# A change to a kernel

A Trainium2 kernel in Tile for eight cores. Each change is traced through the code before it is run; then its result is given, and at the end why.

## The inputs

From the reference program:

~~~python
kernel_name = 'mk_audio_tower_d1_tok_audfeat512_r4_913191'
~~~

The reference program's inputs, by name, type and shape, before any split over the cores:

~~~text
x: bfloat16 [16, 32, 750]
L0_tok_W_ve: bfloat16 [128, 32]
L0_tok_b_ve: bfloat16 [128]
L0_tok_W_lin: bfloat16 [128, 128]
L0_tok_b_lin: bfloat16 [128]
L0_attn_wq: bfloat16 [128, 128]
L0_attn_bq: bfloat16 [128]
L0_attn_wk: bfloat16 [128, 128]
L0_attn_bk: bfloat16 [128]
L0_attn_wv: bfloat16 [128, 128]
L0_attn_bv: bfloat16 [128]
L0_attn_wg: bfloat16 [128, 128]
L0_attn_bg: bfloat16 [128]
L0_ffn_Wr: bfloat16 [128, 8]
L0_ffn_W1: bfloat16 [8, 128, 512]
L0_ffn_b1: bfloat16 [8, 512]
L0_ffn_W2: bfloat16 [8, 512, 128]
L0_ffn_b2: bfloat16 [8, 128]
~~~

## The kernel

This version passes the check below. Parts that the changes do not touch are left out, as marked.

~~~python
import numpy as np
import ml_dtypes
import concourse.bass as bass
from concourse import mybir
from concourse.libnrt import PhysicalAddress, logical_to_physical_core_id
from concourse.kernels.custom_comms.operand import get_peer_info
from concourse.kernels.custom_comms.mesh import tile_mesh_allgather_device, tile_mesh_alltoall_device
F32 = mybir.dt.float32
BF = mybir.dt.bfloat16
A = mybir.ActivationFunctionType
OP = mybir.AluOpType
X = mybir.AxisListType.X
GROUPS = [list(range(8))]
NB, T, E, H = 2, 750, 128, 8
C = 125
NCH = 6
NT = 12
CAP = 1024
SLOT = 64
def input_shard_spec():
    return {"x": (("core_a", "core_b", "hbm"), None, None)}
LIM = 11.5
GRID = [0.3, 0.9, 1.15, 1.35, 1.55, 1.85, 2.4]
COARSE, FINE = 1, 5
def _search_consts():
    e = np.array([-LIM] + GRID + [LIM])
    w = np.diff(e)
    steps = [(j + 1) * 8.0 ** -(k + 1) for k in range(COARSE + FINE) for j in range(7)]
    row = np.concatenate([GRID, w[:7], [-LIM], w[1:] - w[:-1], [w[0]], [CAP - 0.5] * 4, [2 * CAP - 1 - 8 * NT * C] * 3, [CAP - 0.5] * 7, steps])
    return np.tile(row, (128, 1)).astype(np.float32)
def _consts():
# ... lines 32 to 55 stand in the diff
    v, s, p, g = nc.vector, nc.scalar, nc.tensor, nc.gpsimd
    fc, bc_, qtab_np, vtab_np = _consts()
    d_fc = nc.inline_tensor(fc, name="c_f32")
    d_bc = nc.inline_tensor(bc_, name="c_bf16")
    sc_np = _search_consts()
# ... lines 61 to 294 stand in the diff
        nrm = le[:, 0, NT:NT + 1]
        lo = ct([128, 1], F32, "lo")
        wid = ct([128, 1], F32, "wid")
        th = ct([128, 7], F32, "th")
        nth = ct([128, 7], F32, "nth")
        nlo = ct([128, 1], F32, "nlo")
        cnt = ct([128, 7], BF, "cnt")
        pas = ct([128, 8], F32, "pas")
        pas2 = ct([128, 8], F32, "pas2")
        num = ct([128, 1], F32, "num")
        gs = ct([128, 16], F32, "gs")
        jst = ct([128, COARSE + FINE, 7], F32, "jst")
        res = ct([128, 2, 4], F32, "res")
        allr = ct([128, 2, 8, 4], F32, "allr")
        v.memset(res[:], 0.0)
        v.memset(pas[:], 1.0)
        cvec = sc[:, 23:30]
        P = ct([128, NT, 4, SLOT, 2], BF, "P")
        Pw = ct([128, NT, 4, SLOT, 2], BF, "Pw")
        PT = ct([128, 4, NT, C], BF, "PT")
        XT = ct([128, 8, 4, SLOT], BF, "XT")
        YT = ct([128, 4, 4, SLOT, 2], BF, "YT")
        Y = ct([128, 4, 4, 128], BF, "Y")
        ob = ct([128, 4, 384], BF, "ob")
        v.memset(ob[:], 0.0)
        wt = ct([128, 8, NT], F32, "wt")
        mk = ct([128, 8, NT], F32, "mk")
        mkb = ct([128, 8, 4, 3], BF, "mkb")
        cmb = ct([128, 8, 4, 3], BF, "cmb")
        wb = ct([128, NT, 8], BF, "wb")
        posm = ct([128, NT, 8], F32, "posm")
        posb = ct([128, NT, 8], BF, "posb")
        cmx = ct([128, 1], F32, "cmx")
        cmi = ct([128, 1], mybir.dt.int32, "cmi")
        with tc.psum_pool(name="pf", bufs=1) as pp, tc.sbuf_pool(name="hp", bufs=2) as hp:
            pq = pp.tile([128, 512], F32, name="pq")
            def count(k, plan):
                for jj, c in enumerate(plan):
                  scr = hp.tile([128, 8, NT], BF, name="scr" + c)
                  with nc.allow_low_precision(reason="integers up to 96 are exact in bfloat16"):
                    if c == "s":
                        s.activation(scr[:C], lev, A.Sign, bias=nth[:C, jj:jj + 1], accum_out=cnt[:C, jj:jj + 1])
                    else:
                        (v if c == "v" else g).tensor_scalar(scr[:C], lev, th[:C, jj:jj + 1], None, OP.is_ge, OP.add, accum_out=cnt[:C, jj:jj + 1])
                pc = pq[:, 8 * (k % 2):8 * (k % 2) + 7]
                p.matmul(pc, lhsT=oneb2[:C], rhs=cnt[:C], start=True, stop=True, skip_group_check=True)
                return pc
            def uniform(k, plan):
                v.tensor_scalar(th[:], jst[:, k], lo[:], None, OP.add)
                if "s" in plan:
                    v.tensor_scalar(nth[:, 4:7], th[:, 4:7], -1.0, None, OP.mult)
                pc = count(k, plan)
                v.scalar_tensor_tensor(pas2[:, 0:7], pc, 1.0, sc[:, 23:30] if "s" in plan else sc[:, 30:37], OP.mult, OP.is_ge, accum_out=num[:])
                v.scalar_tensor_tensor(lo[:], num[:], jst[:, k, 0:1], lo[:], OP.mult, OP.add)
            v.tensor_scalar(th[:], sc[:, 0:7], nrm, None, OP.mult)
            v.tensor_scalar(gs[:], sc[:, 7:23], nrm, None, OP.mult)
            v.tensor_scalar(nth[:], th[:], -1.0, None, OP.mult)
            pc = count(1, "vvvvsss")
            mx1 = ct([128, 1], F32, "mx1")
            m2 = ct([1, 1], F32, "m2")
            nm = ct([128, 1], F32, "nm")
            ex = ct([128, 8, NT], F32, "ex")
            es = ct([128, 1], F32, "es")
            v.tensor_reduce(mx1[:C], lev, mybir.AxisListType.XY, OP.max)
            p.transpose(pq[0:1, 256:256 + C], mx1[:C, :], identf[:C, :C])
            v.tensor_tensor(pas[:, 0:7], pc, cvec, OP.is_ge)
            v.scalar_tensor_tensor(pas2[:], pas[:], 1.0, gs[:, 8:16], OP.mult, OP.mult, accum_out=wid[:])
            v.scalar_tensor_tensor(pas2[:], pas[:], 1.0, gs[:, 0:8], OP.mult, OP.mult, accum_out=lo[:])
            v.tensor_scalar(jst[:].rearrange("p k j -> p (k j)"), sc[:, 37:], wid[:], None, OP.mult)
            for k in range(COARSE):
                uniform(k, "vvvvsss")
            v.tensor_reduce(m2[:], pq[0:1, 256:256 + C], X, OP.max)
            p.matmul(pq[:, 400:401], lhsT=onesf[0:1, :], rhs=m2[:], start=True, stop=True, skip_group_check=True)
            v.tensor_copy(res[:, 0, 1:2], pq[:, 400:401])
            v.tensor_scalar(nm[:], res[:, 0, 1:2], -1.0, None, OP.mult)
            s.activation(ex[:C], lev, A.Exp, bias=nm[:C], accum_out=es[:C])
            p.matmul(pq[:, 402:403], lhsT=onesf[:C, :], rhs=es[:C], start=True, stop=True, skip_group_check=True)
            v.reciprocal(res[:, 0, 2:3], pq[:, 402:403])
            v.tensor_copy(res[:, 0, 0:1], lo[:])
            tile_mesh_allgather_device(tc, allr[:, 0], res[:, 0], "R p f -> S p R f", replica_groups=GROUPS)
            v.tensor_tensor(wt[:C], lgl, allr[:C, 0, :, 1:2].to_broadcast([C, 8, NT]), OP.subtract)
            s.activation(wt[:C], wt[:C], A.Exp)
            v.tensor_tensor(wt[:C], wt[:C], allr[:C, 0, :, 2:3].to_broadcast([C, 8, NT]), OP.mult)
            v.memset(cmb[:C, :, :, 0:1], 0.0)
            mkv = mkb[:C].rearrange("p e g i -> p e (g i)")
            v.tensor_tensor(mkv, lgl, allr[:C, 0, :, 0:1].to_broadcast([C, 8, NT]), OP.is_ge)
            v.tensor_copy(cmb[:C, :, :, 1:2], mkb[:C, :, :, 0:1])
            v.tensor_tensor(cmb[:C, :, :, 2:3], mkb[:C, :, :, 0:1], mkb[:C, :, :, 1:2], OP.add)
            pos = pq[:, 128:224]
            p.matmul(pos[:C], lhsT=incl[:C], rhs=mkb[:C].rearrange("p e g i -> p (e g i)"), start=True, stop=False, skip_group_check=True)
            p.matmul(pos[:C], lhsT=oneb[:C], rhs=cmb[:C].rearrange("p e g i -> p (e g i)"), start=False, stop=True, skip_group_check=True)
            v.tensor_tensor(posb[:C].rearrange("p t e -> p e t"), pos[:C].rearrange("p (e t) -> p e t", e=8), mkv, OP.mult)
            def pairs(x, t):
                return x[:C, t, :].rearrange("p (j o e) -> p j o e", o=1, e=2).to_broadcast([C, 4, SLOT, 2])
            def gather():
                for gr in range(4):
                    pg = pp.tile([128, 512], F32, name="pg", bufs=3)
                    for i in range(3):
                        t = gr * 3 + i
                        v.tensor_tensor(P[:C, t], iota[:C].rearrange("p (o c e) -> p o c e", o=1, e=2).to_broadcast([C, 4, SLOT, 2]),
                                        pairs(posb, t), OP.is_equal)
                        p.matmul(pg[:], lhsT=xf[:C, t, :], rhs=P[:C, t].rearrange("p j c e -> p (j c e)"), start=(i == 0), stop=(i == 2))
                    s.copy(XT[:, :, gr, :].rearrange("p (j e) c -> p j e c", e=2), pg[:].rearrange("p (j c e) -> p j e c", j=4, e=2))
            def experts():
                for e in range(8):
                    hh = hp.tile([128, 4, 256], BF, name="hh")
                    xe = XT[:, e].rearrange("p g c -> p (g c)")
                    for k in range(4):
                        pu = pp.tile([128, 256], F32, name="pu", bufs=3)
                        p.matmul(pu[:], lhsT=w1[:, e, k * 128:(k + 1) * 128], rhs=xe, start=True, stop=True)
                        s.activation(hh[:, k, :], pu[:], A.Gelu, bias=b1f[:, e, k:k + 1])
                    py = pp.tile([128, 256], F32, name="py")
                    for k in range(4):
                        p.matmul(py[:], lhsT=w2[:, e, k, :], rhs=hh[:, k, :], start=(k == 0), stop=(k == 3))
                    j = e // 2
                    yt = v.tensor_scalar(YT[:, j, :, :, e % 2], py[:].rearrange("p (g c) -> p g c", g=4), b2f[:, e:e + 1], None, OP.add)
                    if e >= 3:
                        tc.add_manual_dep(yt.ins, wb_ins.ins.name, mybir.DependencyInfo(mybir.DependencyClass.NoSync, mybir.DependencyReason.DATA),
                                          reason="weights before the later experts")
                    if e % 2:
                        pyt = pp.tile([128, 512], F32, name="pg", bufs=3)[:].bitcast(BF).rearrange("p (g d) -> p g d", d=128)
                        for gr in range(4):
                            p.transpose(pyt[:, gr, :], YT[:, j, gr].rearrange("p c e -> p (c e)"), identb)
                        v.tensor_copy(Y[:, :, j, :], pyt[:, 0:4])
            def spread():
                for t in range(NT):
                    en = g if t % 2 else v
                    en.tensor_tensor(Pw[:C, t], P[:C, t], pairs(wb, t), OP.mult)
                    ppt = pp.tile([128, 512], F32, name="pg", bufs=3)[:].bitcast(BF).rearrange("p (g d) -> p g d", d=128)
                    for j in range(4):
                        p.transpose(ppt[:, j, :C], Pw[:C, t, j].rearrange("p c e -> p (c e)"), identb[:C, :C])
                    v.tensor_copy(PT[:, :, t, :], ppt[:, 0:4, :C])
            def combine(first):
                for gr in range(4):
                    po = pp.tile([128, 512], F32, name="pg", bufs=3)
                    for jj in range(3):
                        o = po[:C, 128 * jj:128 * jj + 128]
                        if first:
                            p.matmul(o, lhsT=h2T[:, 3 * gr:3 * gr + 3, :].rearrange("p t c -> p (t c)")[:, jj::3], rhs=identb,
                                     start=True, stop=False, skip_group_check=True)
                        for j in range(4):
                            p.matmul(o, lhsT=PT[:, j, 3 * gr:3 * gr + 3, :].rearrange("p t c -> p (t c)")[:, jj::3], rhs=Y[:, gr, j, :],
                                     start=(j == 0 and not first), stop=(j == 3), skip_group_check=True)
                    if first:
                        v.tensor_copy(ob[:C, gr, :], po[:C, 0:384])
                    else:
                        v.tensor_tensor(ob[:C, gr, :], ob[:C, gr, :], po[:C, 0:384], OP.add)
# ... lines 442 to 444 left out
            tile_mesh_allgather_device(tc, allr[:, 1], res[:, 1], "R p f -> S p R f", replica_groups=GROUPS)
            v.tensor_tensor(mk[:C], lgl, allr[:C, 1, :, 0:1].to_broadcast([C, 8, NT]), OP.is_ge)
            wb_ins = v.tensor_tensor(wb[:C].rearrange("p t e -> p e t"), wt[:C], mk[:C], OP.mult)
# ... lines 448 to 467 left out
~~~

## The check

Each version is built for the chip and then run in the instruction-level simulator with its race detector on. The run must end, and the outputs must be finite and agree with the reference within bounds. A version can fail by a data race, a semaphore race, a deadlock, NaN or inf, wrong values, a read of memory that it has not written, or a refusal by the build. The simulator fills memory that was never written with NaN and refuses most reads of bytes that still belong to an earlier tile. Tile gives a tile its slot at its first write; tiles of one tag take their slots in the order in which the code first writes them, while other ready work may be reordered; a deadlock over slots is found when the kernel is built. The race detector takes semaphore waits and drains, with what follows from them, as order. Queue order serves between TensorE's matmuls and transposes, except in the row-tile case below; on another engine it does not order a compute instruction's write after an earlier compute instruction's read, whatever the distance. It also counts as data races, when nothing orders them, two engines on one PSUM bank and 32-partition quadrant, reads included; two matmuls from different row tiles of one tiling mode into one bank and quadrant; and two Pool instructions in which different Q7 cores both read or both write the same 16 partitions, the cores being counted from each operand's start partition. A wait on an engine's compute instruction covers its earlier compute instructions. Most reads of SBUF or PSUM bytes last written under another tensor's name are refused, padding included.

## Change 1, to the kernel above

~~~diff
--- before.py
+++ after.py
@@ -32,24 +32,26 @@
     gam = 1.0 - 2.0 ** (-5.0 - np.arange(H, dtype=np.float64))
     t = np.arange(T)
     hd = np.repeat(np.arange(H), 16)
-    g = gam[hd]
-    q = 0.25 * g[:, None] ** (-t[None, :].astype(np.float64))
-    qt = np.zeros((128, 2, T))
-    qt[hd % 2 == 0, 0] = q[hd % 2 == 0]
-    qt[hd % 2 == 1, 1] = q[hd % 2 == 1]
+    ga = gam[hd]
+    qt = 0.25 * ga[:, None] ** (-t[None, :].astype(np.float64))
     vt = np.zeros((128, NCH, 128))
     for n in range(NCH):
-        vt[:C, n] = g[None, :] ** (n * C + np.arange(C)[:, None])
+        vt[:C, n] = ga[None, :] ** (n * C + np.arange(C)[:, None])
     eye = np.eye(128)
-    cen = eye - 1.0 / 128
-    bm = (hd[:, None] == hd[None, :]).astype(np.float64)
-    f = np.concatenate([eye, cen, bm], axis=1).astype(np.float32)
+    u = np.full(128, 128.0 ** -0.5)
+    w = u - eye[127]
+    rot = eye - 2.0 * np.outer(w, w) / (w @ w)
+    rot0 = rot.copy()
+    rot0[127] = 0.0
+    f = np.concatenate([eye, rot0.T, rot], axis=1).astype(np.float32)
     mask = np.zeros((128, C))
     mask[:C] = (np.arange(C)[:, None] >= np.arange(C)[None, :])
     incl = (np.arange(128)[:, None] <= np.arange(C)[None, :])
     iota = np.tile(np.repeat(np.arange(1, SLOT + 1), 2), (128, 1))
-    b = np.concatenate([eye, np.full((128, 128), 1.0 / 128), mask, incl, np.ones((128, C)), iota], axis=1).astype(ml_dtypes.bfloat16)
-    return f, b, qt.reshape(128, -1).astype(np.float32), vt.reshape(128, -1).astype(np.float32)
+    bm = (hd[:, None] == hd[None, :]).astype(np.float64)
+    eo = np.stack([hd % 2 == 0, hd % 2 == 1], axis=1)
+    b = np.concatenate([eye, np.full((128, 128), 1.0 / 128), mask, incl, np.ones((128, 128)), iota, bm, eo], axis=1)
+    return f, b.astype(ml_dtypes.bfloat16), qt.astype(np.float32), vt.reshape(128, -1).astype(np.float32)
 def kernel(tc, ins, outs):
     nc = tc.nc
     out = outs[0]
@@ -61,234 +63,253 @@
     d_sc = nc.inline_tensor(sc_np, name="c_sc")
     d_qt = nc.inline_tensor(qtab_np, name="c_qt")
     d_vt = nc.inline_tensor(vtab_np, name="c_vt")
+    d_one = nc.inline_tensor(np.ones((1, NB * T), ml_dtypes.bfloat16), name="c_one")
     with tc.sbuf_pool(name="cst", bufs=1) as cp, tc.sbuf_pool(name="wk", bufs=2) as wp:
         def ct(shape, dt, name):
             return cp.tile(shape, dt, name=name)
         xs = ct([64, T], BF, "xs")
         nc.sync.dma_start(out=xs[:], in_=ins["x"].rearrange("b c t -> (b c) t"))
-        cb = ct([128, 381 + 2 * C + 2 * SLOT], BF, "cb")
+        cb = ct([128, bc_.shape[1]], BF, "cb")
         nc.scalar.dma_start(out=cb[:], in_=d_bc[:, :])
+        wn = ct([128, 5, 128], BF, "wn")
+        names = ["L0_tok_W_lin", "L0_attn_wq", "L0_attn_wk", "L0_attn_wv", "L0_attn_wg"]
+        nc.sync.dma_start(out=wn[:, 0, :], in_=ins[names[0]][:, :])
         cf = ct([128, 384], F32, "cf")
         nc.scalar.dma_start(out=cf[:], in_=d_fc[:, :])
-        wn = ct([128, 5, 128], BF, "wn")
-        for i, k in enumerate(["L0_tok_W_lin", "L0_attn_wq", "L0_attn_wk", "L0_attn_wv", "L0_attn_wg"]):
-            nc.sync.dma_start(out=wn[:, i, :], in_=ins[k][:, :])
         wve = ct([128, 32], BF, "wve")
         nc.sync.dma_start(out=wve[:], in_=ins["L0_tok_W_ve"][:, :])
-        cols = ct([128, 4], BF, "cols")
-        for i, k in enumerate(["L0_tok_b_ve", "L0_tok_b_lin", "L0_attn_bq", "L0_attn_bk"]):
-            nc.sync.dma_start(out=cols[:, i:i + 1], in_=ins[k].rearrange("(p o) -> p o", o=1))
+        cols = ct([128, 2], BF, "cols")
+        for i, k in enumerate(["L0_tok_b_ve", "L0_tok_b_lin"]):
+            nc.gpsimd.dma_start(out=cols[:, i:i + 1], in_=ins[k].rearrange("(p o) -> p o", o=1))
+        for i in range(1, 5):
+            (nc.sync if i < 4 else nc.scalar).dma_start(out=wn[:, i, :], in_=ins[names[i]][:, :])
+        wT = ct([128, 4, 128], BF, "wT")
+        for i, k in enumerate(["L0_attn_bq", "L0_attn_bk", "L0_attn_bv", "L0_attn_bg"]):
+            nc.gpsimd.dma_start(out=wT[127:128, i, :], in_=ins[k].rearrange("(o p) -> o p", o=1))
+        xn = ct([128, 2, T], BF, "xn")
+        nc.gpsimd.dma_start(out=xn[127:128].rearrange("p b t -> p (b t)"), in_=d_one[:, :])
+        qtab = ct([128, T], F32, "qtab")
+        nc.scalar.dma_start(out=qtab[:], in_=d_qt[:, :])
+        vtab = ct([128, NCH, 128], F32, "vtab")
+        nc.sync.dma_start(out=vtab[:].rearrange("p a t -> p (a t)"), in_=d_vt[:, :])
         wr = ct([128, 8], BF, "wr")
-        nc.sync.dma_start(out=wr[:], in_=ins["L0_ffn_Wr"][:, :])
-        brow = ct([1, 384], BF, "brow")
-        for i, k in enumerate(["L0_attn_bk", "L0_attn_bv", "L0_attn_bg"]):
-            nc.sync.dma_start(out=brow[:, i * 128:(i + 1) * 128], in_=ins[k].rearrange("(o p) -> o p", o=1))
+        nc.gpsimd.dma_start(out=wr[:], in_=ins["L0_ffn_Wr"][:, :])
+        rows = ct([40, 128], BF, "rows")
+        nc.gpsimd.dma_start(out=rows[0:32], in_=ins["L0_ffn_b1"].rearrange("e (k p) -> (e k) p", p=128))
+        nc.gpsimd.dma_start(out=rows[32:40], in_=ins["L0_ffn_b2"][:, :])
         sc = ct([128, sc_np.shape[1]], F32, "sc")
         nc.gpsimd.dma_start(out=sc[:], in_=d_sc[:, :])
-        qtab = ct([128, 2, T], F32, "qtab")
-        nc.scalar.dma_start(out=qtab[:].rearrange("p a t -> p (a t)"), in_=d_qt[:, :])
-        vtab = ct([128, NCH, 128], F32, "vtab")
-        nc.scalar.dma_start(out=vtab[:].rearrange("p a t -> p (a t)"), in_=d_vt[:, :])
         w1 = ct([128, 8, 512], BF, "w1")
         w2 = ct([128, 8, 4, 128], BF, "w2")
-        for e in range(8):
-            nc.scalar.dma_start(out=w1[:, e, :], in_=ins["L0_ffn_W1"][e])
-        for e in range(8):
-            nc.scalar.dma_start(out=w2[:, e, :, :], in_=ins["L0_ffn_W2"][e].rearrange("(k p) d -> p k d", p=128))
-        b1b = ct([128, 8, 4], BF, "b1b")
-        for e in range(8):
-            nc.gpsimd.dma_start(out=b1b[:, e, :], in_=ins["L0_ffn_b1"][e].rearrange("(k p) -> p k", p=128))
-        b2b = ct([128, 8], BF, "b2b")
-        nc.gpsimd.dma_start(out=b2b[:], in_=ins["L0_ffn_b2"].rearrange("e d -> d e"))
+        nc.sync.dma_start(out=w1[:], in_=ins["L0_ffn_W1"].rearrange("e d f -> d e f"))
+        for e in range(0, 8, 4):
+            nc.sync.dma_start(out=w2[:, e:e + 4].rearrange("p e k d -> p (e k) d"),
+                              in_=ins["L0_ffn_W2"][e:e + 4].rearrange("e (k p) d -> p (e k) d", p=128))
         every = ct([128, 8, 4, 384], BF, "every")
         g.memset(every[:].rearrange("p r g d -> p (r g d)").bitcast(F32), 0.0)
         identb = cb[:, 0:128]
         onesm = cb[:, 128:256]
-        tri = cb[:, 256:381]
-        incl = cb[:, 381:381 + C]
-        oneb2 = ct([128, 128], BF, "oneb2")
-        g.memset(oneb2[:], 1.0)
-        oneb = cb[:, 381 + C:381 + 2 * C]
-        iota = cb[:, 381 + 2 * C:381 + 2 * C + 2 * SLOT]
+        o = 256
+        tri = cb[:, o:o + C]
+        incl = cb[:, o + C:o + 2 * C]
+        o += 2 * C
+        oneb2 = cb[:, o:o + 128]
+        oneb = cb[:, o:o + C]
+        iota = cb[:, o + 128:o + 256]
+        bmb = cb[:, o + 256:o + 384]
+        eob = cb[:, o + 384:o + 386]
         identf = cf[:, 0:128]
-        cenf = cf[:, 128:256]
-        bmf = cf[:, 256:384]
-        ones1 = ct([1, 128], BF, "ones1")
-        v.memset(ones1[:], 1.0)
+        rotf = cf[:, 256:384]
+        d = ct([64, T], F32, "d")
+        nine = ct([64, T], F32, "nine")
+        ini = ct([64, 1], F32, "ini")
+        sf = ct([64, T], F32, "sf")
+        sb = ct([64, T], F32, "sb")
+        sm = ct([65, T], F32, "sm")
+        smb = ct([65, T], BF, "smb")
+        v.memset(nine[:], 0.9)
+        v.memset(d[:, 0:1], 0.0)
+        g.memset(sm[64:65, :], 1.0)
+        g.memset(smb[64:65, :], 1.0)
+        hh2 = slice(T // 2, T), slice(0, T // 2)
+        v.tensor_tensor(d[:, 1:T], xs[:, 1:T], xs[:, 0:T - 1], OP.subtract)
+        v.tensor_scalar(ini[:], d[:, T - 1:T], 10.0, None, OP.mult)
+        v.tensor_tensor_scan(sf[:], nine[:], d[:], 0.0, OP.mult, OP.add)
+        v.tensor_tensor_scan(sb[:, 375:][:, ::-1], nine[:, 375:], d[:, 375:][:, ::-1], ini[:], OP.mult, OP.add)
+        v.tensor_tensor(smb[0:64, 375:], sf[:, 375:], sb[:, 375:], OP.add)
+        v.tensor_tensor_scan(sb[:, :375][:, ::-1], nine[:, :375], d[:, :375][:, ::-1], sb[:, 375:376], OP.mult, OP.add)
+        v.tensor_tensor(smb[0:64, :375], sf[:, :375], sb[:, :375], OP.add)
+        g.tensor_tensor(sm[0:64, 375:], sf[:, 375:], sb[:, 375:], OP.add)
+        g.tensor_tensor(sm[0:64, :375], sf[:, :375], sb[:, :375], OP.add)
         wvef = ct([128, 2, 65], F32, "wvef")
         blf = ct([128, 65], F32, "blf")
-        v.memset(wvef[:], 0.0)
-        v.memset(blf[:], 0.0)
+        g.memset(wvef[:], 0.0)
+        g.memset(blf[:], 0.0)
         for b in range(2):
-            v.tensor_scalar(wvef[:, b, 32 * b:32 * b + 32], wve[:], 0.05, None, OP.mult)
-            v.tensor_copy(wvef[:, b, 64:65], cols[:, 0:1])
-        v.tensor_copy(blf[:, 64:65], cols[:, 1:2])
-        bqk = ct([128, 2], F32, "bqk")
-        v.tensor_copy(bqk[:], cols[:, 2:4])
+            s.mul(wvef[:, b, 32 * b:32 * b + 32], wve[:], 0.05)
+            s.copy(wvef[:, b, 64:65], cols[:, 0:1])
+        s.copy(blf[:, 64:65], cols[:, 1:2])
+        wlinf = ct([128, 128], F32, "wlinf")
+        s.copy(wlinf[:], wn[:, 0, :])
+        wlt = ct([128, 256], F32, "wlt")
+        w2b = ct([65, 2, 128], F32, "w2b")
+        w2n = ct([65, 2, 128], BF, "w2n")
+        wnT = ct([128, 512], F32, "wnT")
+        wrc = ct([128, 8], F32, "wrc")
+        wr9 = ct([128, 2, 9], BF, "wr9")
+        wsq = ct([128, 8], F32, "wsq")
+        wnrm = ct([128, 8], F32, "wnrm")
+        onesf = ct([128, 128], F32, "onesf")
         b1f = ct([128, 8, 4], F32, "b1f")
-        g.tensor_copy(b1f[:], b1b[:])
         b2f = ct([128, 8], F32, "b2f")
-        g.tensor_copy(b2f[:], b2b[:])
-        wlinf = ct([128, 128], F32, "wlinf")
-        v.tensor_copy(wlinf[:], wn[:, 0, :])
-        wrf = ct([128, 8], F32, "wrf")
-        v.tensor_copy(wrf[:], wr[:])
-        wlt = ct([128, 256], F32, "wlt")
-        w2b = ct([65, 2, 256], F32, "w2b")
-        wT = ct([128, 4, 128], BF, "wT")
-        wrc = ct([128, 8], F32, "wrc")
+        g.memset(onesf[:], 1.0)
+        g.memset(wr9[:], 1.0 / 128)
+        g.memset(wr9[:, 1, 8:9], 0.0)
         with tc.psum_pool(name="pw", bufs=1) as pp:
-            pt = pp.tile([128, 4, 128], BF, name="pt")
-            for i in range(4):
-                p.transpose(pt[:, i, :], wn[:, 1 + i, :], identb)
-            v.tensor_copy(wT[:], pt[:])
             pl = pp.tile([128, 256], F32, name="pl")
             p.matmul(pl[:], lhsT=wlinf[:], rhs=cf[:, 0:256], start=True, stop=True)
-            v.tensor_copy(wlt[:], pl[:])
+            s.copy(wlt[:], pl[:])
             for b in range(2):
                 p2 = pp.tile([65, 256], F32, name=f"p2{b}")
                 p.matmul(p2[:], lhsT=wvef[:, b, :], rhs=wlt[:], start=True, stop=False)
                 p.matmul(p2[:], lhsT=blf[:], rhs=cf[:, 0:256], start=False, stop=True)
-                v.tensor_copy(w2b[:, b, :], p2[:])
-            pr = pp.tile([128, 8], F32, name="pr")
-            p.matmul(pr[:], lhsT=cenf, rhs=wrf[:], start=True, stop=True)
-            v.tensor_copy(wrc[:], pr[:])
-            wsq = ct([128, 8], F32, "wsq")
-            v.tensor_tensor(wsq[:], wrc[:], wrc[:], OP.mult)
-            onesf = ct([128, 128], F32, "onesf")
-            g.memset(onesf[:], 1.0)
-            pn = pp.tile([128, 8], F32, name="pn")
-            p.matmul(pn[:], lhsT=onesf[:], rhs=wsq[:], start=True, stop=True)
-            wnrm = ct([128, 8], F32, "wnrm")
-            s.activation(wnrm[:], pn[:], A.Ln)
-            s.activation(wnrm[:], wnrm[:], A.Exp, scale=0.5)
-        d = ct([64, T], F32, "d")
-        v.memset(d[:, 0:1], 0.0)
-        v.tensor_tensor(d[:, 1:T], xs[:, 1:T], xs[:, 0:T - 1], OP.subtract)
-        nine = ct([64, T], F32, "nine")
-        g.memset(nine[:], 0.9)
-        ini = ct([64, 1], F32, "ini")
-        v.tensor_scalar(ini[:], d[:, T - 1:T], 10.0, None, OP.mult)
-        sf = ct([64, T], F32, "sf")
-        sb = ct([64, T], F32, "sb")
-        v.tensor_tensor_scan(sf[:], nine[:], d[:], 0.0, OP.mult, OP.add)
-        v.tensor_tensor_scan(sb[:, ::-1], nine[:], d[:, ::-1], ini[:], OP.mult, OP.add)
-        sm = ct([65, T], F32, "sm")
-        g.memset(sm[64:65, :], 1.0)
-        v.tensor_tensor(sm[0:64, :], sf[:], sb[:], OP.add)
+                s.copy(w2n[:, b, :], p2[:, 128:256])
+                s.copy(w2b[:, b, :], p2[:, 0:128])
+            pt = pp.tile([128, 4, 128], BF, name="pt")
+            for i in range(4):
+                p.transpose(pt[:, i, :], wn[:, 1 + i, :], identb)
+            s.copy(wnT[:].rearrange("p (i e) -> p i e", i=4), pt[:])
+            pw = pp.tile([128, 512], F32, name="pw")
+            p.matmul(pw[:], lhsT=rotf, rhs=wnT[:], start=True, stop=True)
+            s.copy(wT[0:127].rearrange("p i e -> p (i e)"), pw[0:127])
+            pr = pp.tile([128, 64], F32, name="pr")
+            p.matmul(pr[:, 0:8], lhsT=onesm, rhs=wr[:], start=True, stop=True)
+            v.tensor_tensor(wrc[:], wr[:], pr[:, 0:8], OP.subtract)
+            g.tensor_copy(wr9[:, 0, 0:8], wrc[:])
+            g.tensor_tensor(wr9[:, 1, 0:8], wrc[:], wr9[:, 0, 0:8], OP.subtract)
+            g.tensor_tensor(wsq[:], wrc[:], wrc[:], OP.mult)
+            p.matmul(pr[:, 8:16], lhsT=onesf[:], rhs=wsq[:], start=True, stop=True, skip_group_check=True)
+            v.tensor_copy(wnrm[:], pr[:, 8:16])
+            g.tensor_scalar(wnrm[:], wnrm[:], 0.0, 0.5, OP.add, OP.pow)
+            pb = pp.tile([128, 40], BF, name="pb")
+            p.transpose(pb[:], rows[:], identb[:40, :40])
+            v.tensor_copy(b1f[:].rearrange("p e k -> p (e k)"), pb[:, 0:32])
+            v.tensor_copy(b2f[:], pb[:, 32:40])
+        qT = ct([128, 2, T], BF, "qT")
+        kT = ct([128, 2, 2, T], BF, "kT")
         eps = ct([128, 1], F32, "eps")
-        v.memset(eps[:], 1e-5)
-        xn = ct([128, 2, T], BF, "xn")
-        qT = ct([128, 2, 2, T], BF, "qT")
-        kT = ct([128, 2, T], BF, "kT")
+        g.memset(eps[:], 1e-5)
+        eof = ct([128, 2], F32, "eof")
+        v.tensor_copy(eof[:], eob)
         with tc.psum_pool(name="pl1", bufs=2) as pp:
-            for b in range(2):
-                for hf in range(2):
-                    sl = slice(375 * hf, 375 * hf + 375)
+            for hf in (1, 0):
+                sl = slice(375 * hf, 375 * hf + 375)
+                for b in range(2):
                     ph = pp.tile([128, 375], F32, name="ph")
-                    p.matmul(ph[:], lhsT=w2b[:, b, 128:256], rhs=sm[:, sl], start=True, stop=True)
+                    p.matmul(ph[:], lhsT=w2n[:, b, :], rhs=smb[:, sl], start=True, stop=True)
                     sq = wp.tile([128, 375], BF, name="sq")
                     s.activation(sq[:], ph[:], A.Square)
                     pv = pp.tile([128, 375], F32, name="pv")
                     p.matmul(pv[:], lhsT=onesm, rhs=sq[:], start=True, stop=True)
                     rs = wp.tile([128, 375], F32, name="rs")
-                    s.activation(rs[:], pv[:], A.Ln, bias=eps[:])
-                    s.activation(rs[:], rs[:], A.Exp, scale=-0.5)
-                    v.tensor_tensor(xn[:, b, sl], ph[:], rs[:], OP.mult)
-                    pq = pp.tile([128, 375], F32, name="pq")
-                    p.matmul(pq[:], lhsT=wT[:, 0, :], rhs=xn[:, b, sl], start=True, stop=True)
-                    for eo in range(2):
-                        v.scalar_tensor_tensor(qT[:, eo, b, sl], pq[:], bqk[:, 0:1], qtab[:, eo, sl], OP.add, OP.mult)
+                    s.activation(rs[:], pv[:], A.Sqrt, bias=eps[:])
+                    v.tensor_tensor(xn[0:127, b, sl], ph[0:127], rs[0:127], OP.divide)
+                    pq_ = pp.tile([128, 375], F32, name="pq_")
+                    p.matmul(pq_[:], lhsT=wT[:, 0, :], rhs=xn[:, b, sl], start=True, stop=True)
+                    v.tensor_tensor(qT[:, b, sl], pq_[:], qtab[:, sl], OP.mult)
                     pk = pp.tile([128, 375], F32, name="pk")
                     p.matmul(pk[:], lhsT=wT[:, 1, :], rhs=xn[:, b, sl], start=True, stop=True)
-                    s.activation(kT[:, b, sl], pk[:], A.Identity, bias=bqk[:, 1:2])
-        kk = ct([128, NCH, 2, 128], BF, "kk")
-        vv = ct([128, NCH, 2, 128], BF, "vv")
-        gt = ct([128, NCH, 2, 128], F32, "gt")
-        with tc.psum_pool(name="pkv", bufs=2) as pp:
-            for n in range(NCH):
-                pg = pp.tile([128, 2, 512], F32, name="pg")
-                for b in range(2):
-                    p.matmul(pg[:C, b, 0:384], lhsT=ones1[:, 0:C], rhs=brow[:], start=True, stop=False)
-                    p.matmul(pg[:C, b, 0:384], lhsT=xn[:, b, n * C:(n + 1) * C],
-                             rhs=wT[:, 1:4, :].rearrange("p a t -> p (a t)"), start=False, stop=True)
-                s.copy(kk[:C, n], pg[:C, :, 0:128])
-                th = wp.tile([128, 2, 128], F32, name="th")
-                s.activation(th[:C], pg[:C, :, 256:384], A.Tanh, scale=0.5)
-                v.tensor_tensor(vv[:C, n], pg[:C, :, 128:256], vtab[:C, n:n + 1, :].to_broadcast([C, 2, 128]), OP.mult)
-                v.scalar_tensor_tensor(gt[:C, n], th[:C], 1.0, pg[:C, :, 256:384], OP.add, OP.mult)
+                    s.activation(kT[:, 0, b, sl], pk[:], A.Copy, scale=eof[:, 0:1])
+                    v.tensor_scalar(kT[:, 1, b, sl], pk[:], eof[:, 1:2], None, OP.mult)
         h2 = ct([128, NT, 128], F32, "h2")
-        st6 = ct([128, NT, 6], F32, "st6")
-        mv = ct([128, NT, 2], F32, "mv")
-        with tc.psum_pool(name="pst", bufs=1) as pps, tc.psum_pool(name="po", bufs=1) as ppo, \
-                tc.psum_pool(name="pkvs", bufs=1) as ppk:
-            kvp = ppk.tile([128, 2, 128], F32, name="kvp")
+        h2T = ct([128, NT, C], BF, "h2T")
+        ms = ct([128, NT], F32, "ms")
+        with tc.psum_pool(name="pret", bufs=1) as pp:
+            misc = pp.tile([128, 512], F32, name="misc")
+            kvp = misc[:, 0:256].rearrange("p (b d) -> p b d", b=2)
+            plg = misc[:, 256:256 + 9 * NT].rearrange("p (b n k) -> p b n k", b=2, k=9)
             S = None
             for n in range(NCH - 1, -1, -1):
                 cs = slice(n * C, (n + 1) * C)
+                kk = wp.tile([128, 2, 128], BF, name="kk")
+                vv = wp.tile([128, 2, 128], BF, name="vv")
+                gt = wp.tile([128, 2, 128], F32, name="gt")
+                th = wp.tile([128, 2, 128], F32, name="th")
+                pg = pp.tile([128, 2, 512], F32, name="pgv")
+                for b in range(2):
+                    p.matmul(pg[:C, b, 0:384], lhsT=xn[:, b, cs], rhs=wT[:, 1:4, :].rearrange("p a t -> p (a t)"), start=True, stop=True)
+                s.activation(th[:C], pg[:C, :, 256:384], A.Tanh, scale=0.5)
+                v.tensor_tensor(vv[:C], pg[:C, :, 128:256], vtab[:C, n:n + 1, :].to_broadcast([C, 2, 128]), OP.mult)
+                if n > 0:
+                    s.copy(kk[:C], pg[:C, :, 0:128])
+                v.scalar_tensor_tensor(gt[:C], th[:C], 1.0, pg[:C, :, 256:384], OP.add, OP.mult)
                 sm_t = []
                 for gi in range(4):
-                    ps = pps.tile([128, 2, 2, C], F32, name=f"ps{gi}")
+                    ps = pp.tile([128, 2, 2, C], F32, name="ps", bufs=2)
                     r = slice(32 * gi, 32 * gi + 32)
                     for b in range(2):
-                        p.matmul(ps[:C, b], lhsT=kT[r, b, cs], rhs=qT[r, :, b, cs], start=True, stop=True)
+                        for eo in range(2):
+                            p.matmul(ps[:C, b, eo], lhsT=kT[r, eo, b, cs], rhs=qT[r, b, cs], start=True, stop=True)
                     sT = wp.tile([128, 2, 2, C], BF, name=f"sT{gi}")
-                    if gi < 2:
-                        v.tensor_tensor(sT[:C].rearrange("p a b c -> p (a b) c"), ps[:C].rearrange("p a b c -> p (a b) c"),
-                                        tri[:C].unsqueeze(1).to_broadcast([C, 4, C]), OP.mult)
+                    sv, pv_ = sT[:C].rearrange("p a b c -> p (a b) c"), ps[:C].rearrange("p a b c -> p (a b) c")
+                    if gi < 1:
+                        v.tensor_tensor(sv, pv_, tri[:C].unsqueeze(1).to_broadcast([C, 4, C]), OP.mult)
                     else:
-                        s.copy(sT[:C], ps[:C])
-                        g.affine_select(sT[:C].rearrange("p a b c -> p (a b) c"), sT[:C].rearrange("p a b c -> p (a b) c"),
-                                        pattern=[[0, 4], [-1, C]], compare_op=OP.is_ge, fill=0.0, base=0, channel_multiplier=1)
+                        s.copy(sv, pv_)
+                        g.affine_select(sv, sv, pattern=[[0, 4], [-1, C]], compare_op=OP.is_ge, fill=0.0, base=0, channel_multiplier=1)
                     sm_t.append(sT)
-                for b in range(2):
-                    po = ppo.tile([128, 128], F32, name=f"po{b}")
+                po = pp.tile([128, 4, 128], F32, name="po", bufs=2)
+                for b in range(2):
+                    p.matmul(po[:C, 2 + b], lhsT=sm[:, cs], rhs=w2b[:, b, :], start=True, stop=True, skip_group_check=True)
+                for b in range(2):
                     first = True
                     if S is not None:
-                        for eo in range(2):
-                            p.matmul(po[:C], lhsT=qT[:, eo, b, cs], rhs=S[:, b, :], start=first, stop=False, skip_group_check=True)
-                            first = False
+                        p.matmul(po[:C, b], lhsT=qT[:, b, cs], rhs=S[:, b, :], start=True, stop=False, skip_group_check=True)
+                        first = False
                     for h in range(8):
-                        p.matmul(po[:C, 16 * h:16 * h + 16], lhsT=sm_t[h // 2][:C, b, h % 2, :], rhs=vv[:C, n, b, 16 * h:16 * h + 16],
+                        p.matmul(po[:C, b, 16 * h:16 * h + 16], lhsT=sm_t[h // 2][:C, b, h % 2, :], rhs=vv[:C, b, 16 * h:16 * h + 16],
                                  start=first, stop=(h == 7), skip_group_check=True)
                         first = False
-                    t = b * NCH + n
-                    ph = ppo.tile([128, 128], F32, name="ph1")
-                    p.matmul(ph[:C], lhsT=sm[:, cs], rhs=w2b[:, b, 0:128], start=True, stop=True)
-                    u = wp.tile([128, 128], F32, name="u")
-                    v.scalar_tensor_tensor(u[:C], po[:C], 0.5, gt[:C, n, b, :], OP.mult, OP.mult)
-                    v.tensor_tensor(h2[:C, t, :], ph[:C], u[:C], OP.add)
-                    v.bn_stats(st6[:C, t, :], h2[:C, t, :])
-                    v.bn_aggr(mv[:C, t, :], st6[:C, t, :])
                 if n > 0:
                     for b in range(2):
-                        p.matmul(kvp[:, b, :], lhsT=kk[:C, n, b, :], rhs=vv[:C, n, b, :], start=(n == NCH - 1 and b == 0), stop=(n == 1),
+                        p.matmul(kvp[:, b, :], lhsT=kk[:C, b, :], rhs=vv[:C, b, :], start=(n == NCH - 1 and b == 0), stop=(n == 1),
                                  skip_group_check=True)
                     S = wp.tile([128, 2, 128], BF, name="S")
-                    v.tensor_tensor(S[:], kvp[:], bmf.unsqueeze(1).to_broadcast([128, 2, 128]), OP.mult)
-        lg = ct([128, 8, NT + 1], F32, "lg")
-        lgl = lg[:C, :, 0:NT]
-        rs2 = ct([128, NT], F32, "rs2")
-        xf = ct([128, NT, 128], BF, "xf")
-        h2T = ct([128, NT, C], BF, "h2T")
-        v.memset(lg[:], -1e30)
-        v.tensor_copy(lg[:, :, NT:NT + 1], wnrm[:].unsqueeze(2))
-        s.activation(rs2[:C], mv[:C, :, 1], A.Ln, bias=eps[:C])
-        s.activation(rs2[:C], rs2[:C], A.Exp, scale=-0.5)
-        with tc.psum_pool(name="ptr", bufs=2) as pp:
-            plg = pp.tile([128, NT, 8], F32, name="plg", bufs=1)
-            for t0 in range(0, NT, 4):
-                px = pp.tile([128, 4, C], F32, name="px")
-                for k in range(4):
-                    p.transpose(px[:, k, :], h2[:C, t0 + k, :], identf[:C, :C])
-                hT = wp.tile([128, 4, C], F32, name="hT")
-                s.copy(hT[:], px[:])
-                g.tensor_copy(h2T[:, t0:t0 + 4, :], hT[:])
-                for k in range(4):
-                    p.matmul(plg[:C, t0 + k, :], lhsT=hT[:, k, :], rhs=wrc[:], start=True, stop=True)
-            v.tensor_tensor(lgl.rearrange("p e t -> p t e"), plg[:C], rs2[:C].unsqueeze(2).to_broadcast([C, NT, 8]), OP.mult)
-            for t in range(NT):
-                v.tensor_scalar(xf[:C, t, :], h2[:C, t, :], mv[:C, t, 0:1], rs2[:C, t:t + 1], OP.subtract, OP.mult)
+                    v.tensor_tensor(S[:], kvp, bmb.unsqueeze(1).to_broadcast([128, 2, 128]), OP.mult)
+                u = wp.tile([128, 2, 128], F32, name="u")
+                h2n = h2[:C].rearrange("p (b n) d -> p n b d", b=2)[:, n]
+                v.scalar_tensor_tensor(u[:C], po[:C, 0:2], 0.5, gt[:C], OP.mult, OP.mult)
+                v.tensor_tensor(h2n, po[:C, 2:4], u[:C], OP.add)
+                px = pp.tile([128, 2, C], F32, name="px")
+                for b in range(2):
+                    p.transpose(px[:, b, :], h2n[:, b], identf[:C, :C])
+                hi = h2T[:].rearrange("p (b n) c -> p n b c", b=2)[:, n]
+                lo_ = wp.tile([128, 2, C], BF, name="lo_")
+                s.copy(hi, px[:])
+                v.tensor_tensor(lo_[:], px[:], hi, OP.subtract)
+                for b in range(2):
+                    t = b * NCH + n
+                    p.matmul(plg[:C, b, n], lhsT=hi[:, b], rhs=wr9[:, 0], start=True, stop=False, skip_group_check=True)
+                    p.matmul(plg[:C, b, n], lhsT=hi[:, b], rhs=wr9[:, 1], start=False, stop=False, skip_group_check=True)
+                    p.matmul(plg[:C, b, n], lhsT=lo_[:, b], rhs=wr9[:, 0], start=False, stop=True, skip_group_check=True)
+                    sqj = wp.tile([128, 128], BF, name="sqj")
+                    s.activation(sqj[:C], h2[:C, t, :], A.Square, scale=128.0 ** -0.5, accum_out=ms[:C, t:t + 1])
+            lg = ct([128, 8, NT + 1], F32, "lg")
+            lgl = lg[:C, :, 0:NT]
+            mean = ct([128, NT], F32, "mean")
+            var = ct([128, NT], F32, "var")
+            rs2 = ct([128, NT], F32, "rs2")
+            xf = ct([128, NT, 128], BF, "xf")
+            plt = misc[:, 256:256 + 9 * NT].rearrange("p (t k) -> p k t", k=9)
+            g.memset(lg[:], -1e30)
+            g.tensor_copy(lg[:, :, NT:NT + 1], wnrm[:].unsqueeze(2))
+            v.tensor_copy(mean[:C], plt[:C, 8])
+            v.tensor_tensor(var[:C], mean[:C], mean[:C], OP.mult)
+            v.tensor_tensor(var[:C], ms[:C], var[:C], OP.subtract)
+            g.tensor_scalar(rs2[:C], var[:C], 1e-5, -0.5, OP.add, OP.pow)
+            v.tensor_tensor(lgl, plt[:C, 0:8], rs2[:C].unsqueeze(1).to_broadcast([C, 8, NT]), OP.mult)
+        for t in range(NT):
+            g.tensor_scalar(xf[:C, t, :], h2[:C, t, :], mean[:C, t:t + 1], rs2[:C, t:t + 1], OP.subtract, OP.mult)
         le = ct([128, 8, NT + 1], F32, "le")
         tile_mesh_alltoall_device(tc, le[:], lg[:], replica_groups=GROUPS)
         lev = le[:C, :, 0:NT]
~~~

### Trace

1. The hunks in order.
   - `_consts`: `rot` replaces `cen`, `qt` loses its parity axis, and `cb` grows to 128+128+125+125+128+128+128+2 = 892 columns (mask `bm` and parity columns `eo` added).
   - Loads: `d_one`, `wT[127:128]`, `xn[127:128]` and `rows` are loaded by DMA; `w1` and `w2` are loaded in three DMAs.
   - Front: the backward scan is split at 375; `smb` is a bf16 copy of `sm`.
   - Pool `pw`: tags `pl`, `p20`, `p21`, `pt`, `pw`, `pr`, `pb`.
   - Pool `pl1`: `Sqrt` plus `divide`; `kT` carries the parity instead of `qT`.
   - Pool `pret`: tags `misc`, `pgv`, `ps`(2), `po`(2), `px`. One loop over chunks now also makes the transposes and router logits. `kvp` and `plg` are both views of `misc`.
   - Tail: mean and variance come from `plg` column 8 and `ms`.

2. Column offsets of `cb`: `tri` 256:381, `incl` 381:506, `o` = 506, `oneb2` 506:634, `oneb` 506:631, `iota` 634:762, `bmb` 762:890, `eob` 890:892. They match the order of the concatenation and the total of 892.

3. Does the rotation keep the layer norm? `w = u - eye[127]` makes `rot` the symmetric reflection that sends `u` to axis 127, so coordinate 127 of the rotated row is the mean part, and `rot0[127] = 0.0` removes it. The other 127 coordinates have the centred norm. `p.matmul(pw[:], lhsT=rotf, rhs=wnT[:], ...)` gives `rot @ W.T`, and row 127 is replaced by the bias, with `xn[127]` = 1 from `d_one`. Bytes: `xn[0:127]` by the divide, `xn[127:128]` by DMA; `wT[0:127]` by `s.copy`, `wT[127:128]` by DMA. Every row that the matmuls read has a writer.

4. Is the split scan right? The second half runs from 749 down to 375 from `ini`. The first runs from 374 down to 0 with initial value `sb[:, 375:376]`, which is the last value of the former. The recurrence is unchanged. Tile sees the read of `sb` column 375 and orders it.

5. Pool `pw` banks: seven tags at one bank each. `pr[:, 8:16]` is written by TensorE after `wsq`, which needs `wrc`, which is the VectorE read of `pr[:, 0:8]`, so the data chain orders that bank. `rows` has 40 written partitions, and the transpose uses `identb[:40, :40]`, with output bf16 like the input. Both close.

6. Pool operations at partition 64: `g.memset(sm[64:65, :], 1.0)` and its twin for `smb` start at 64, so core 0 handles them, while `wvef` is a full memset in which core 4 has partitions 64–79. Could the detector count this pair? The bytes differ, and the printed lines do not show whether waits fall between them. This remains a possible fault, not a shown one.

7. Pool `pret` banks: `misc` 1, `pgv` 2, `ps` 2 (2·2·125·4 = 2000 bytes each), `po` 2, `px` 1 (1000 bytes). The total is 8, which is the capacity. Row tiles: each `ps` tile takes matmuls from only one `r = slice(32 * gi, ...)`, and a slot returns only after its evacuation, so two row tiles do not meet in a bank.

8. Operands in this loop: each VectorE instruction has at most one PSUM tensor (`po` with `gt`, `px` with `hi`, `kvp` with `bmb`, `plt` with `rs2`). The Pool instructions (`affine_select` on `sv`, `xf`, `rs2`) read SBUF only. No engine is given memory that it cannot reach.

9. Flags in `po`. The two columns `2 + b` are single matmuls with start and stop. Then b=0 starts its group, and b=1's start clears the bank's bits after group 0 has ended. For n = 5, `S` is None: head 0 has `start=first` true on 16 columns, and heads 1 to 7 find clear bits and overwrite. This is correct.

10. Flags in `misc`. `kvp = misc[:, 0:256]` and `plg = misc[:, 256:256 + 9 * NT]` (256:364) lie in one 2 KiB bank of 512 fp32 columns. `kvp` is one running accumulation over chunks: `start=(n == NCH - 1 and b == 0), stop=(n == 1)`. Only the first matmul at n = 5 has the start flag. `plg` uses `start=True` for each (b, n), with output partitions 0–124, which is all four quadrants. Does a `plg` start disturb the open `kvp` group? The Trainium skill on PSUM says that a matmul with the first flag clears the written bits of the entire 2 KiB bank in the quadrants it writes, not only its own columns, and that a later matmul without the flag then overwrites, with no error.

11. First trips by hand, in code order.
    - n = 5: `kvp[0]` start, bits clear, written; `kvp[1]` without start, bits clear, overwritten as wanted. `S` = kv5, which is right. Then `plg[0, 5]` with `start=True` clears the bits of columns 0:256, and the data stays.
    - n = 4: `po` uses `S` = kv5, correct. `kvp[0]` with start false finds clear bits and stores kv4 over kv5; `kvp[1]` does the same. `S` = kv4 instead of kv5 + kv4. Then `plg[:, 4]` clears again.
    - n = 3: `po` takes kv4 only. n = 2 takes kv3 only.
    - n = 1: stores kv1 alone. n = 0: `S` = kv1 instead of the sum of five chunks.

12. Could reordering save it by running every `kvp` matmul before the first `plg` start? `kvp` at n = 1 needs `vv` from `pgv` of n = 1. `pgv` has one buffer, so it waits for `gt` of n = 2. `gt` has two buffers from `wp`, so n = 2 waits for `u` of n = 4. By then `h2` of n = 5, earlier in the code, has had its inputs long before, and its `plg` work is ready and earlier in code order. Even a shift by one chunk would only move which terms vanish. If `kvp` of n = 4 goes first, the one at n = 3 drops kv5 and kv4. The four distant sums surviving whole would need all `plg` starts held back past n = 1, which the order of the code gives no cause for.

13. Does `skip_group_check=True` alter that? The bits act as in step 10, and the simulator follows them.

14. Is the loss large enough? `gam` for head 7 is 1 − 2^-12, so a chunk 125 steps away keeps about 0.97 of its weight, and 625 steps about 0.86. For that head, chunk 0 loses four of five chunk sums. The error enters `h2`, then the router logits and the experts chosen. The values stay finite, since lost terms only shrink a sum.

15. Router precision, briefly: of the four products of the halves, `hi` times both halves of `wr9`, plus `lo_` times the high half, leaves out only low × low. Column 8 of `wr9` is 1/128, exact in bf16, with its low half 0.0. This part is sound.

16. Weighing. Step 11 is met on the code's order, and step 12 leaves no likely schedule that avoids it. Step 6 is only possible. No refusal by the build, NaN or unwritten read was found. Forecast: the run ends, finite, with a retention state that lacks earlier chunks, so the outputs differ from the reference beyond the bounds.

Verdict before the run: it gives wrong values (chance of passing: 9 in 100).

### Result

The version was refused by the build.

~~~text
AssertionError: tensor_scalar on nc.gpsimd: op0=add and op1=pow must each be one of bypass, add, subtract, mult, max, min, is_equal, is_gt, is_ge, is_le, is_lt, the Pool engine's TENSOR_SCALAR op set (neuron-cc: NCC_IXCG966 "Instruction engine check failed (Pool)"; a bit-vector op pair is a Vector-engine-only form there, NCC_IBIR766). not_equal and the bit-vector ops run on nc.vector.tensor_scalar; divide, pow, mod and abs_max on neither engine's tensor_scalar
~~~

## Trying a fix

The message refuses `op0=add` with `op1=pow` on `nc.gpsimd`, and adds that `pow` runs on neither engine's `tensor_scalar`. The change writes it twice: `g.tensor_scalar(wnrm[:], wnrm[:], 0.0, 0.5, OP.add, OP.pow)` and the same pair with 1e-5 and -0.5 for `rs2`. Moving either to VectorE would not help. ScalarE must take the roots, with `v.reciprocal` for the inverse. The message also excludes `divide` from `tensor_scalar`; whether `v.tensor_tensor` accepts it is not shown, so the `xn` line takes a reciprocal and a product as a precaution. The refusal also hides step 10's fault: each `plg` start clears the written bits of `kvp` in their shared bank. `kvp`'s start at n = 5 already clears the `plg` columns, so `plg` needs no start.

~~~diff
--- before.py
+++ after.py
@@ -191,5 +191,5 @@
             p.matmul(pr[:, 8:16], lhsT=onesf[:], rhs=wsq[:], start=True, stop=True, skip_group_check=True)
             v.tensor_copy(wnrm[:], pr[:, 8:16])
-            g.tensor_scalar(wnrm[:], wnrm[:], 0.0, 0.5, OP.add, OP.pow)
+            s.activation(wnrm[:], wnrm[:], A.Sqrt)
             pb = pp.tile([128, 40], BF, name="pb")
             p.transpose(pb[:], rows[:], identb[:40, :40])
@@ -214,5 +214,6 @@
                     rs = wp.tile([128, 375], F32, name="rs")
                     s.activation(rs[:], pv[:], A.Sqrt, bias=eps[:])
-                    v.tensor_tensor(xn[0:127, b, sl], ph[0:127], rs[0:127], OP.divide)
+                    v.reciprocal(rs[:], rs[:])
+                    v.tensor_tensor(xn[0:127, b, sl], ph[0:127], rs[0:127], OP.mult)
                     pq_ = pp.tile([128, 375], F32, name="pq_")
                     p.matmul(pq_[:], lhsT=wT[:, 0, :], rhs=xn[:, b, sl], start=True, stop=True)
@@ -290,5 +291,5 @@
                 for b in range(2):
                     t = b * NCH + n
-                    p.matmul(plg[:C, b, n], lhsT=hi[:, b], rhs=wr9[:, 0], start=True, stop=False, skip_group_check=True)
+                    p.matmul(plg[:C, b, n], lhsT=hi[:, b], rhs=wr9[:, 0], start=False, stop=False, skip_group_check=True)
                     p.matmul(plg[:C, b, n], lhsT=hi[:, b], rhs=wr9[:, 1], start=False, stop=False, skip_group_check=True)
                     p.matmul(plg[:C, b, n], lhsT=lo_[:, b], rhs=wr9[:, 0], start=False, stop=True, skip_group_check=True)
@@ -307,5 +308,6 @@
             v.tensor_tensor(var[:C], mean[:C], mean[:C], OP.mult)
             v.tensor_tensor(var[:C], ms[:C], var[:C], OP.subtract)
-            g.tensor_scalar(rs2[:C], var[:C], 1e-5, -0.5, OP.add, OP.pow)
+            s.activation(rs2[:C], var[:C], A.Sqrt, bias=eps[:C])
+            v.reciprocal(rs2[:C], rs2[:C])
             v.tensor_tensor(lgl, plt[:C, 0:8], rs2[:C].unsqueeze(1).to_broadcast([C, 8, NT]), OP.mult)
         for t in range(NT):
~~~

Both `pow` operations are gone, and the replacements use forms the kernel already has. Each `plg` slice has its own nine columns with clear bits, so its first product overwrites and the next two add, while `kvp` keeps its sum. This needs the first `kvp` matmul to stay ahead of `plg`, as the code order has it. No tile is added, so PSUM stays at eight banks. Root accuracy near a routing threshold and another hidden refusal or race remain as risks, but passing is more likely. Chance of passing: 72 in 100.

The patched version passed the check.

The run confirms that the patched version, which was not run on a chip, builds and agrees with the reference. It cures the refusal and gives up the roots on Pool and the `divide`. The reciprocal in the `xn` line and the `plg` hunk were not tested alone, so neither is proven necessary. "ScalarE must take the roots" goes too far: the message excludes `pow` from `tensor_scalar` and rules on no other instruction.

## Why change 1 failed

The deciding rule comes from the builder's message: an engine's `tensor_scalar` accepts a fixed set of ops, and both ops of the pair have to be in it, whatever the operands and memory. Before the change both roots were `A.Ln` and `A.Exp` activations on ScalarE, which that rule does not touch. The `divide` stands in a VectorE `tensor_tensor`, outside the message's rule.

The trace in hindsight. Step 8 stopped short. It set out to check operands, truly said "The Pool instructions (`affine_select` on `sv`, `xf`, `rs2`) read SBUF only" and closed on memory reach alone. The ops of the `rs2` line were not tested against Pool, and step 5 passed over the same form on `wnrm`. The diff showed both lines moving a root from ScalarE activations to a Pool `tensor_scalar` with a new op, which was the place to stop and raise the doubt. Step 16's "No refusal by the build, NaN or unwritten read was found" followed, as to the refusal, from that gap, and so did its forecast that the run ends and the verdict of wrong values, since there was no program to run.

The fault of steps 10 and 11 follows from the PSUM page's clearing rule, but the refusal came first, so its effect was not run. The patched version drops the start flag of `plg`, so its pass does not show what the flag would have done. Step 14's "lost terms only shrink a sum" is false for terms of either sign, though the values could still be finite. Step 16's "beyond the bounds" was not shown, since the check's bounds are not printed.

To carry over. When a change puts a new op into a `tensor_scalar` or moves one to another engine, check that engine's allowed ops for both op0 and op1 before tracing values; `pow` is in neither the Pool set nor the VectorE set. A build refusal comes ahead of any wrong number.
